# A change to a kernel

A Trainium2 kernel in raw Bass. Each change is traced through the code before it is run; then its result is given, and at the end why.

## The inputs

The reference program's inputs, by name, type and shape:

~~~text
x: float32 [2048, 256]
adj: float32 [2048, 2048]
L0_gnn_weight: float32 [256, 256]
L2_gnn_Wq: float32 [256, 256]
L2_gnn_bq: float32 [256]
L2_gnn_Wk: float32 [256, 256]
L2_gnn_bk: float32 [256]
L2_gnn_Wv: float32 [256, 256]
L2_gnn_bv: float32 [256]
L3_gnn_Wks: float32 [8, 256, 64]
L3_gnn_Wqs: float32 [8, 256, 64]
L3_gnn_Wvs: float32 [8, 256, 64]
L3_gnn_Wo: float32 [8, 64, 256]
~~~

## The kernel

This version passes the check below. Parts that the changes do not touch are left out, as marked.

~~~python
import concourse.bass as bass
from concourse import mybir
from contextlib import ExitStack
F32 = mybir.dt.float32
F32R = mybir.dt.float32r
I32 = mybir.dt.int32
ALU = mybir.AluOpType
ACT = mybir.ActivationFunctionType
AX = mybir.AxisListType
P = 128
N = 2048
D = 256
TILES = N // P
DC = D // P
BLK = 512
CHUNKS = N // BLK
SUB = BLK // P
HELD = 4
HEADS = 8
KD = 64
HK = HEADS * KD
LN_EPS = 1e-5
EDGE_EPS = 1e-12
ATT_SCALE = float(D) ** -0.5
HEAD_SCALE = float(KD) ** -0.5
IDENTITY_BIAS = 0.01
MASK_VAL = 1e16
LOWEST = -3.0e38
Z_LAG = 3
FLAG_STEPS = 10
NORMS_BOUND = (1e8 / (D * HEAD_SCALE)) ** 2
def active(t, lag, count=TILES):
    return not isinstance(t, int) or lag <= t < count + lag
def wait(eng, sem, value):
    if not isinstance(value, int) or value > 0:
        eng.wait_ge(sem, value)
def own_instruction(eng, held):
    eng.sem_inc(held, 1)
def over_tiles(eng, step, lag=0, count=TILES, peel=2, slots=2, tail=0):
    for t in range(peel):
        step(t, t % slots)
    with eng.Fori(peel // slots, (count - tail) // slots) as group:
        for s in range(slots):
            step(group * slots + s, s)
    for t in range(count - tail, count + lag):
        step(t, t % slots)
def loaded(t, s, slots=2):
    return (t - s) * (16 // slots) + 16
def tile_cols(t):
    return bass.ds(t * P, P)
def f32(ap):
    return ap.bitcast(F32)
def build(nc, x, xT, adj, adjT, adj_diag, w0, wqT, bq, wkT, bk, wvT, bv, hwk, hwq, hwv, hwvT, hwo, hwo_rows,
          ident_in, out):
    with ExitStack() as ctx:
        def sb(name, shape, dt=F32):
            return ctx.enter_context(nc.sbuf_tensor(name, shape, dt))
        def sem(name):
            return ctx.enter_context(nc.semaphore(name))
        X = sb("X", [P, TILES, D])
        with nc.sbuf_tensor("XT_low", [P, N], F32) as heads, \
                nc.sbuf_tensor("wv_hi", [P, DC, D + 2], F32R) as wv_hi, \
                nc.sbuf_tensor("wv_lo", [P, DC, D + 2], F32R) as wv_lo:
            pass
        XT = sb("XT", [P, DC, N])
        opA_hi = sb("opA_hi", [P, TILES, D], F32R)
        opA_lo = sb("opA_lo", [P, TILES, D], F32R)
        with nc.sbuf_tensor("opB_hi", [P, TILES, D], F32R) as opB_hi, \
                nc.sbuf_tensor("opB_lo", [P, TILES, D], F32R) as opB_lo, \
                nc.sbuf_tensor("edges", [P, CHUNKS, BLK], F32R) as edges:
# ... lines 71 to 90 left out
        wvo_sb = sb("wvo_sb", [P, DC, D])
# ... lines 92 to 97 left out
        with nc.sbuf_tensor("sign_out", [P, N], mybir.dt.bfloat16) as sign_out:
# ... lines 99 to 123 left out
        xn = sb("xn", [P, 2, D])
# ... lines 125 to 128 left out
        xT_tile = sb("xT_tile", [P, 2, DC, P])
# ... lines 130 to 135 left out
        y3 = vf
# ... lines 137 to 143 left out
        psum = ctx.enter_context(nc.psum_tensor("psum", [P, 8, BLK], F32))
        wide = psum[:, 0:CHUNKS, :]
        bank = [psum[:, CHUNKS + i, :] for i in range(4)]
# ... lines 147 to 152 left out
        held_rows_out = psum[0:1, CHUNKS:CHUNKS + 2, :]
        held_rows = xn[0:1, 0, :].rearrange("p (w i) -> p w i", w=2)
        held_columns = bank[0][:, 0:2]
        edges_flat = edges[:, :, :].rearrange("p q n -> p (q n)")
        xw_out = [bank[(v + 2) % 4][:, 0:D] for v in range(4)]
        wvo_out = [bank[3][:, c * D:(c + 1) * D] for c in range(DC)]
        totals = bank[2][0:1, 0:4]
        acc_weighted = [wide[:, s, 0:D] for s in range(2)]
        rc_out = [wide[:, 2 + s, 0:P] for s in range(2)]
        inc = [incidences[:, k, :] for k in range(2)]
        HALF = N // 2
        xT_out1 = bank[0][:, 0:D].rearrange("p (c q) -> p c q", c=DC)
        value_out = bank[2][:, 0:D + 2]
        wq_rows_out, wk_rows_out = (bank[k][:, :].rearrange("p (k d) -> p k d", k=DC) for k in (0, 2))
        m_out = bank[1][:, :].rearrange("p (c d) -> p c d", c=DC)
        fold_columns = bank[3][:, 0:8]
        q_first = [bank[3][:, o * D:(o + 1) * D] for o in range(DC)]
        q_out = bank[3][:, 0:D]
        xT_out2 = bank[3][:, D:2 * D].rearrange("p (c q) -> p c q", c=DC)
        attended = bank[2][:, 0:D]
        mixed = bank[2][:, D:2 * D]
        ident_in_sem, x_in = sem("ident_in"), [sem(f"x_in{k}") for k in range(2)]
        xT_in, w_in, stage_vo_in, stage_qk_in = (sem(n) for n in ("xT_in", "w_in", "stage_vo_in", "stage_qk_in"))
        row_in = [sem(f"row_in{s}") for s in range(4)]
        row_summed, row_counted = sem("row_summed"), sem("row_counted")
        held_lo_done, held_summed, held_row, held_column, held_taken = (
            sem(n) for n in ("held_lo", "held_summed", "held_row", "held_column", "held_taken"))
        dve_held, pe_held = sem("dve_held"), sem("pe_held")
        consts, ones_ready, ident_ready = sem("consts"), sem("ones_ready"), sem("ident_ready")
        xw_done, wvo_ps, wvo_ready = sem("xw_done"), sem("wvo_ps"), sem("wvo_ready")
        norms_done, degree_step, flag_step = sem("norms_done"), sem("degree_step"), sem("flag_step")
        deg1_done, dinv_done, rcount_done = sem("deg1_done"), sem("dinv_done"), sem("rcount_done")
        z_hi, z_lo, totals_done = sem("z_hi"), sem("z_lo"), sem("totals_done")
        def named(prefix, names):
            return {n: sem(f"{prefix}_{n}") for n in names.split()}
        L0 = named("l0", "in0 in1 hi lo chunk_used acc branch y stats mv veps rstd xn")
        F = named("fold", "rows_ps wq_rows wk_rows m_ps hi lo columns")
        L1 = named("l1", "in0 in1 rc_diag rc_ps heads inc acc y stats mv veps rstd xn rows "
                         "signs xT_ps xT_hi xT_lo keys value_ps row_part value_hi value_lo")
        L2 = named("l2", "in0 in1 q_ps q_hi q_lo scores masked mx nmax exp tr_ps w_hi w_lo attended "
                         "rsum y stats mv veps rstd xn rows xT_ps xT xT_all mixed "
                         "y3 stats3 mv3 veps3 rstd3 out stored0 stored1")
        G = named("l3", "weights key_ps key_hi key_lo value_ps value_hi value_lo adj_in q_ps qf q_hi q_lo "
# ... lines 196 to 211 left out
        def needed(eng):
            eng.wait_ge(flag_step, FLAG_STEPS)
            return eng.value_load(flag_int[0:1, 0:1], min_val=0, max_val=2 * N * N + 1) >= 1
        def heads_and_tiles(eng, per_head, per_tile):
            with eng.Fori(0, HEADS) as h:
                per_head(h)
                with eng.Fori(0, TILES) as t:
                    per_tile(h * TILES + t, t)
        def operand_tiles(t, s):
            if not isinstance(t, int) or t > HELD + 2:
                return [(t - Z_LAG, (s - Z_LAG) % 4)]
            return [(v, v) for v in {HELD: (0,), HELD + 1: (1,), HELD + 2: (2, 3)}.get(t, ())]
        def next_split(t, s):
            if not isinstance(t, int) or HELD + 2 <= t < TILES:
                return [(t - HELD, s, q) for q in range(CHUNKS)]
            return [(0, 0, q) for q in range(CHUNKS)] if t == 0 else [None] * CHUNKS
        def late_split(t):
            return [(1, 1, q) for q in range(CHUNKS) if t == q + 1] if isinstance(t, int) else []
        def score_order(u):
            return (0, 2, 1, 3) if isinstance(u, int) and u == 0 else range(CHUNKS)
        def next_pair(t, s):
            return t + 1 if s == 1 and active(t, 1, TILES - 2) else None
        block = ctx.enter_context(nc.Block())
        later_weights = ((wqT_sb[:, :, :], wqT), (wkT_sb[:, :, :], wkT), (wvT_sb[:, :, :], wvT),
                         (bq_sb[:, :], bq), (bk_sb[:, :], bk), (bv_sb[:, :], bv), (diag[:, :], adj_diag))
        @block.sync
        def _(sp):
            def rows(t, s):
                wait(sp, row_summed, t - 3)
                wait(sp, row_counted, t - 3)
                held = isinstance(t, int) and t < HELD
                sp.dma_start(row_slot[s], (adjT if held else adj)[tile_cols(t), :]).then_inc(row_in[s], 16)
            over_tiles(sp, rows, peel=4, slots=4)
            def blocks0(n, s):
                if isinstance(n, int) and n < 2:
                    sp.wait_ge(row_summed, TILES - 3 + n)
# ... lines 248 to 259 left out
            def blocks1(t, s):
                if isinstance(t, int) and t < 2:
                    sp.wait_ge(L0["lo"], (TILES - HELD - 1 + t) * CHUNKS)
                wait(sp, L1["inc"], (t - 1) * 2)
                wait(sp, L1["signs"], t - 1)
                sp.dma_start(raw[:, s, :], adjT[tile_cols(t), :]).then_inc(L1[f"in{s}"], 16)
            over_tiles(sp, blocks1)
            def attention(t, s):
                if active(t, 4):
                    u = t - 4
                    sp.wait_ge(L2["out"], u + 1)
                    sp.dma_start(out[tile_cols(u), :], out_tile[:, s, :]).then_inc(L2[f"stored{s}"], 16)
                if active(t, 0):
                    if isinstance(t, int) and t < 2:
                        sp.wait_ge(L1["inc"], (TILES - 1 + t) * 2)
                        sp.wait_ge(L1["signs"], TILES - 1 + t)
                    wait(sp, L2["tr_ps"], (t - 1) * CHUNKS)
                    sp.dma_start(raw[:, s, :], adj[tile_cols(t), :]).then_inc(L2[f"in{s}"], 16)
# ... lines 278 to 281 left out
                def weights(h):
                    sp.wait_ge(G["added"], h * TILES + 1)
                    for dst, src in ((head_wq, hwq), (head_wk, hwk), (head_wv, hwv)):
                        sp.dma_start(dst, src.rearrange("p (c h k) -> p c h k", c=DC, h=HEADS)[:, :, h, :])\
                            .then_inc(G["weights"], 16)
                    sp.dma_start(head_wo, hwo_rows[bass.ds(h * KD, KD), :]).then_inc(G["weights"], 16)
                def adjacency(n, t):
                    sp.wait_ge(G["taken"], n + 1)
                    sp.dma_start(adj_sb, adj[tile_cols(t), :]).then_inc(G["adj_in"], 16)
# ... lines 291 to 299 left out
        def _(pool):
# ... lines 301 to 306 left out
            def degree(t, s):
                one = bass.ds(t, 1)
                if isinstance(t, int) and t < HELD:
                    pool.wait_ge(held_taken, t + 1)
                else:
                    pool.wait_ge(row_summed, t + 1)
                nc.gpsimd.tensor_tensor(deg1[:, one], deg[:, one], ones[:, 0:1], ALU.add).then_inc(deg1_done, 1)
                pool.wait_ge(deg1_done, t + 1)
                nc.gpsimd.tensor_tensor(dinv[:, one], deg1[:, one], minus_half[:, 0:1], ALU.pow)\
                    .then_inc(dinv_done, 1)
# ... lines 317 to 320 left out
            def norm_scale(L, t, s):
                pool.wait_ge(L["mv"], t + 1)
                nc.gpsimd.tensor_tensor(veps[:, s, :], mv[:, s, 1:2], ln_eps[:, :], ALU.add).then_inc(L["veps"], 1)
                pool.wait_ge(L["veps"], t + 1)
                nc.gpsimd.tensor_tensor(rstd[:, s, :], veps[:, s, :], minus_half[:, 0:1], ALU.pow)\
                    .then_inc(L["rstd"], 1)
            def keep_rows(L, t, s):
                pool.wait_ge(L["xn"], t + 1)
                if L is L1:
                    nc.gpsimd.tensor_tensor(X2[:, t, :], xn[:, s, :], bv_sb[:, :], ALU.add).then_inc(L["rows"], 1)
                else:
                    nc.gpsimd.tensor_copy(X[:, t, :], xn[:, s, :]).then_inc(L["rows"], 1)
            def step0(t, s):
                norm_scale(L0, t, s)
            over_tiles(pool, step0)
            def step1(t, s):
                if active(t, 0):
                    norm_scale(L1, t, s)
                    keep_rows(L1, t, s)
                if active(t, 1):
                    w = t - 1
                    pool.wait_ge(L1["xT_hi"], w + 1)
                    nc.gpsimd.tensor_copy(keyT_hi[:, :, tile_cols(w)], xT_hi[:, 1 - s, :, :]).then_inc(L1["keys"], 1)
                    pool.wait_ge(L1["xT_lo"], w + 1)
                    nc.gpsimd.tensor_copy(keyT_lo[:, :, tile_cols(w)], xT_lo[:, 1 - s, :, :]).then_inc(L1["keys"], 1)
            pool.wait_ge(w_in, 16 * len(later_weights))
            over_tiles(pool, step1, lag=1)
            def step2(t, s):
                if active(t, 0):
                    norm_scale(L2, t, s)
                    keep_rows(L2, t, s)
                if active(t, 1):
                    u = t - 1
                    pool.wait_ge(L2["mv3"], u + 1)
                    nc.gpsimd.tensor_tensor(veps3[:, :], mv3[:, 1:2], ln_eps[:, :], ALU.add)\
                        .then_inc(L2["veps3"], 1)
                    pool.wait_ge(L2["veps3"], u + 1)
                    nc.gpsimd.tensor_tensor(rstd3[:, :], veps3[:, :], minus_half[:, 0:1], ALU.pow)\
                        .then_inc(L2["rstd3"], 1)
                if active(t, 0):
                    pool.wait_ge(L2["xT"], t + 1)
                    nc.gpsimd.tensor_copy(XT[:, :, tile_cols(t)], xT_tile[:, s, :, :]).then_inc(L2["xT_all"], 1)
            over_tiles(pool, step2, lag=1)
            with pool.If(needed(pool)):
                with pool.Fori(0, TILES) as t:
                    pool.wait_ge(G["mv"], t + 1)
                    nc.gpsimd.tensor_tensor(veps3[:, :], mv3[:, 1:2], ln_eps[:, :], ALU.add).then_inc(G["veps"], 1)
                    pool.wait_ge(G["veps"], t + 1)
                    nc.gpsimd.tensor_tensor(rstd3[:, :], veps3[:, :], minus_half[:, 0:1], ALU.pow)\
                        .then_inc(G["rstd"], 1)
        @block.scalar
        def _(act):
# ... lines 373 to 379 left out
            def degree(t, s):
# ... lines 381 to 388 left out
                if isinstance(t, int) and t == HELD - 1:
                    act.wait_ge(wvo_ps, DC)
                    for c in range(DC):
                        nc.scalar.activation(wvo_sb[:, c, :], wvo_out[c], ACT.Copy).then_inc(wvo_ready, 1)
                    act.wait_ge(ident_in_sem, 16)
                    nc.scalar.activation(ident_r[:, :], ident[:, :], ACT.Copy).then_inc(ident_ready, 1)
# ... lines 395 to 399 left out
            def head_diagonal(t, s):
                wait(act, L1["rc_ps"], t - 1)
                nc.scalar.activation(diag_rc[:, s, :], ident[:, :], ACT.Copy, scale=rcount[:, bass.ds(t, 1)])\
                    .then_inc(L1["rc_diag"], 1)
            over_tiles(act, degree, lag=Z_LAG, peel=8, slots=4)
            act.wait_ge(row_summed, TILES)
            def weight_norms():
                act.wait_ge(L1["signs"], 4)
                act.wait_ge(stage_qk_in, 32)
                for s in range(2):
                    wait(act, norms_done, s)
                    nc.scalar.activation(sign_out[:, 0:HK * DC], stage[:, s, :], ACT.Square,
                                         accum_out=sums[:, 1 + s:2 + s]).then_inc(norms_done, 1)
                act.wait_ge(norms_done, 2)
            def split_hi(L, t, s, q):
                if q == 0:
                    act.wait_ge(L[f"in{s}"], loaded(t, s))
                wait(act, L["chunk_used"], (t - 1) * CHUNKS + q + 1)
                nc.scalar.activation(part_hi[:, q, :], raw[:, s, q * BLK:(q + 1) * BLK], ACT.Copy)\
                    .then_inc(L["hi"], 1)
# ... lines 420 to 444 left out
            def fold_hi():
                act.wait_ge(F["m_ps"], 1)
                nc.scalar.activation(m_hi[:, :, :], m_out, ACT.Copy, scale=ATT_SCALE / 2).then_inc(F["hi"], 1)
                nc.scalar.activation(wv_hi[:, :, 0:D], wvT_sb[:, :, :], ACT.Copy).then_inc(F["hi"], 1)
                nc.scalar.activation(wv_hi[:, :, D:D + 2], fold_columns[:, 0:4].rearrange("p (c k) -> p c k", c=DC),
                                     ACT.Copy).then_inc(F["hi"], 1)
                nc.scalar.activation(q_bias[:, :], fold_columns[:, 4:6], ACT.Copy, scale=ATT_SCALE / 2)\
                    .then_inc(F["columns"], 1)
                nc.scalar.activation(row_bias[:, :], fold_columns[:, 6:7], ACT.Copy).then_inc(F["columns"], 1)
            fold_hi()
            def queries_hi(t, o, q_ps):
                act.wait_ge(L2["q_ps"], t + o + 1)
                wait(act, L2["scores"], t * CHUNKS)
                nc.scalar.activation(q_hi[:, o, :], q_ps, ACT.Identity, bias=q_bias[:, o:o + 1])\
                    .then_inc(L2["q_hi"], 1)
# ... lines 460 to 477 left out
                    if q == 3 and active(t, 2):
                        v = t - 2
                        act.wait_ge(L1["xT_ps"], v + 1)
                        wait(act, L1["value_ps"], v - 1)
                        wait(act, L1["keys"], (v - 1) * 2)
                        nc.scalar.activation(xT_hi[:, s, :, :], xT_out1, ACT.Copy).then_inc(L1["xT_hi"], 1)
                if isinstance(t, int) and t == 3:
                    weight_norms()
            over_tiles(act, step1, lag=3, peel=4, tail=2)
            def weights_hi(u, q):
                act.wait_ge(L2["tr_ps"], u * CHUNKS + q + 1)
                wait(act, L2["attended"], (u - 1) * CHUNKS + q + 1)
                nc.scalar.activation(part_hi[:, q, :], bank[q % 2][:, :], ACT.Copy).then_inc(L2["w_hi"], 1)
            def step2(t, s):
                pair = next_pair(t, s)
                if active(t, 1):
                    for q in range(CHUNKS - 1):
                        weights_hi(t - 1, q)
                if active(t, 2):
                    u = t - 2
                    act.wait_ge(L2["xT_ps"], u + 1)
                    wait(act, L2["mixed"], u - 1)
                    wait(act, L2["xT_all"], u - 1)
                    nc.scalar.activation(xT_tile[:, s, :, :], xT_out2, ACT.Copy).then_inc(L2["xT"], 1)
                if active(t, 1):
                    weights_hi(t - 1, CHUNKS - 1)
                if pair is not None:
                    queries_hi(pair, 0, q_out)
                if active(t, 0):
                    act.wait_ge(L2["nmax"], t + 1)
                    wait(act, L2["rsum"], t - 1)
                    nc.scalar.activation(raw[:, s, :], raw[:, s, :], ACT.Exp, bias=nmax[:, s, :],
                                         accum_out=wsum[:, s, :]).then_inc(L2["exp"], 1)
                if pair is not None:
                    queries_hi(pair, 1, q_out)
            over_tiles(act, step2, lag=2, peel=4, tail=2)
            with act.If(needed(act)):
                def head_operands(h):
                    act.wait_ge(G["key_ps"], h + 1)
                    nc.scalar.activation(head_key_hi, head_key_out, ACT.Copy).then_inc(G["key_hi"], 1)
                    act.wait_ge(G["value_ps"], h + 1)
                    for k in range(2):
                        nc.scalar.activation(head_value_hi[:, k * TILES // 2:(k + 1) * TILES // 2, :],
                                             head_value_out[k], ACT.Copy).then_inc(G["value_hi"], 1)
                def tile(n, t):
                    act.wait_ge(G["qf"], n + 1)
                    nc.scalar.activation(head_q_hi, head_qf, ACT.Copy).then_inc(G["q_hi"], 1)
                    act.wait_ge(G["mx"], 2 * n + 2)
                    nc.scalar.activation(scores_sb, scores_sb, ACT.Exp, bias=nmax[:, 0, :],
                                         accum_out=wsum[:, 0, :]).then_inc(G["exp"], 1)
                    for q in range(CHUNKS):
                        act.wait_ge(G["tr_ps"], n * CHUNKS + q + 1)
                        nc.scalar.activation(part_hi[:, q, :], bank[q % 2][:, :], ACT.Copy).then_inc(G["w_hi"], 1)
                    act.wait_ge(G["head_t_ps"], n + 1)
                    nc.scalar.activation(head_T, head_T_out, ACT.Copy).then_inc(G["head_t"], 1)
                heads_and_tiles(act, head_operands, tile)
        @block.vector
        def _(dve):
            def held_to_row(r):
                dve.wait_ge(held_summed, r + 1)
                nc.vector.tensor_reduce(out=held_rows, in_=held_rows_out.rearrange("p w (k i) -> p w i k", i=P),
                                        axis=AX.X, op=ALU.add).then_inc(held_row, 1)
            def held_to_columns(r):
                dve.wait_ge(held_column, r + 1)
                nc.vector.tensor_copy(deg_count[:, :, r], held_columns).then_inc(held_taken, 1)
# ... lines 543 to 569 left out
            def split_lo(L, t, s, q):
                dve.wait_ge(L["hi"], t * CHUNKS + q + 1)
                nc.vector.tensor_tensor(part_lo[:, q, :], raw[:, s, q * BLK:(q + 1) * BLK], f32(part_hi[:, q, :]),
                                        ALU.subtract).then_inc(L["lo"], 1)
            def statistics(L, u, b):
                dve.wait_ge(L["y"], u + 1)
                nc.vector.bn_stats(stats[:, b, :], ysum[:, b, :]).then_inc(L["stats"], 1)
                dve.wait_ge(L["stats"], u + 1)
                wait(dve, L["rstd"], u - 1)
                own_instruction(dve, dve_held)
                nc.vector.bn_aggr(mv[:, b, :], stats[:, b, :]).then_inc(L["mv"], 1)
            def norm(L, u, b):
                dve.wait_ge(L["rstd"], u + 1)
                if L is not L0:
                    wait(dve, L["rows"], u - 1)
                normed = X[:, u, :] if L is L0 else xn[:, b, :]
                nc.vector.tensor_scalar(normed, ysum[:, b, :], mv[:, b, 0:1], rstd[:, b, :],
                                        ALU.subtract, ALU.mult).then_inc(L["xn"], 1)
            def incidence(t, s, k):
                cols = slice(k * HALF, (k + 1) * HALF)
                part = raw[:, s, cols]
                if k == 0:
                    dve.wait_ge(L1[f"in{s}"], loaded(t, s))
                    dve.wait_ge(L1["rc_ps"], t + 1)
                nc.vector.scalar_tensor_tensor(
                    heads[:, cols].rearrange("p (j i) -> p j i", i=P), part.rearrange("p (j i) -> p j i", i=P), 0.0,
                    rc_out[s].rearrange("p (o i) -> p o i", o=1).broadcast_to([P, HALF // P, P]),
                    ALU.is_gt, ALU.mult).then_inc(L1["heads"], 1)
                dve.wait_ge(L1["heads"], t * 2 + k + 1)
                nc.vector.tensor_tensor(inc[s][:, cols], part, heads[:, cols], ALU.add).then_inc(L1["inc"], 1)
            def step0(t, s):
                for q, chunk in enumerate(next_split(t, s)):
# ... lines 602 to 607 left out
                if active(t, 1):
# ... lines 609 to 618 left out
                    dve.wait_ge(L0["branch"], u + 1)
                    nc.vector.tensor_tensor(ysum[:, b, :], branch[:, :], X[:, u, :], ALU.add).then_inc(L0["y"], 1)
                    statistics(L0, u, b)
                for chunk in late_split(t):
# ... lines 623 to 631 left out
            dve.wait_ge(degree_step, 2)
            nc.vector.tensor_tensor(edge_deg[:, :], head_sum[:, :], deg[:, :], ALU.add).then_inc(degree_step, 1)
            dve.wait_ge(degree_step, 3)
            nc.vector.reciprocal(redge[:, :], edge_deg[:, :]).then_inc(degree_step, 1)
            dve.wait_ge(w_in, 16 * len(later_weights))
            def full_edges():
# ... lines 638 to 647 left out
                dve.wait_ge(flag_step, 4)
                nc.vector.tensor_scalar(signs[:, :], signs[:, :], float(N), None, ALU.add).then_inc(flag_step, 1)
                dve.wait_ge(flag_step, 5)
                nc.vector.reduce_sum(sums[:, 0:1], signs[:, :], axis=AX.X).then_inc(flag_step, 1)
            def mask_scores(u, b, n, q):
                dve.wait_ge(L2["scores"], u * CHUNKS + n + 1)
                own_instruction(dve, dve_held)
                part = raw[:, b, q * BLK:(q + 1) * BLK]
                nc.vector.tensor_tensor_reduce(out=part, in0=wide[:, q, :], in1=part, scale=2.0,
                                               scalar=LOWEST, op0=ALU.add, op1=ALU.max,
                                               accum_out=mx[:, q:q + 1]).then_inc(L2["masked"], 1)
            def queries_lo(t, o, q_ps):
                dve.wait_ge(L2["q_hi"], t + o + 1)
                nc.vector.scalar_tensor_tensor(q_lo[:, o, :], q_ps, q_bias[:, o:o + 1], f32(q_hi[:, o, :]),
                                               ALU.add, ALU.subtract).then_inc(L2["q_lo"], 1)
            def values_fold_lo():
                dve.wait_ge(F["hi"], 3)
                dve.wait_ge(F["columns"], 2)
                nc.vector.tensor_tensor(wv_lo[:, :, 0:D], wvT_sb[:, :, :], f32(wv_hi[:, :, 0:D]), ALU.subtract)\
                    .then_inc(F["lo"], 1)
                nc.vector.tensor_tensor(wv_lo[:, :, D:D + 2], fold_columns[:, 0:4].rearrange("p (c k) -> p c k", c=DC),
                                        f32(wv_hi[:, :, D:D + 2]), ALU.subtract).then_inc(F["lo"], 1)
            def queries_fold_lo():
                nc.vector.scalar_tensor_tensor(m_lo[:, :, :], m_out, ATT_SCALE / 2, f32(m_hi[:, :, :]),
                                               ALU.mult, ALU.subtract).then_inc(F["lo"], 1)
            def step1(t, s):
# ... lines 674 to 705 left out
                if active(t, 1):
                    b, u = 1 - s, t - 1
                    dve.wait_ge(L1["acc"], u + 1)
                    nc.vector.scalar_tensor_tensor(ysum[:, b, :], acc_weighted[b], redge[:, bass.ds(u, 1)],
                                                   X[:, u, :], ALU.mult, ALU.add).then_inc(L1["y"], 1)
                    statistics(L1, u, b)
            over_tiles(dve, step1, lag=3, peel=4)
            def needs_general_path():
                dve.wait_ge(totals_done, 1)
                nc.vector.tensor_copy(flag[0:1, 0:4], totals).then_inc(flag_step, 1)
                dve.wait_ge(flag_step, 7)
                nc.vector.tensor_tensor(flag[0:1, 4:5], flag[0:1, 1:2], flag[0:1, 2:3], ALU.mult)\
                    .then_inc(flag_step, 1)
                dve.wait_ge(flag_step, 8)
                nc.vector.tensor_scalar(flag[0:1, 5:6], flag[0:1, 4:5], NORMS_BOUND, None, ALU.is_ge)\
                    .then_inc(flag_step, 1)
                dve.wait_ge(flag_step, 9)
                nc.vector.tensor_tensor(flag_int[0:1, :], flag[0:1, 0:1], flag[0:1, 5:6], ALU.add)\
                    .then_inc(flag_step, 1)
            def weights_lo(u, q):
                dve.wait_ge(L2["w_hi"], u * CHUNKS + q + 1)
                nc.vector.tensor_tensor(part_lo[:, q, :], bank[q % 2][:, :], f32(part_hi[:, q, :]),
                                        ALU.subtract).then_inc(L2["w_lo"], 1)
            def layer2_sum(u, b):
                dve.wait_ge(L2["attended"], (u + 1) * CHUNKS)
                dve.wait_ge(L2["exp"], u + 1)
                nc.vector.reciprocal(rsum[:, :], wsum[:, b, :]).then_inc(L2["rsum"], 1)
                dve.wait_ge(L2["rsum"], u + 1)
                nc.vector.scalar_tensor_tensor(ysum[:, b, :], attended, rsum[:, :], X2[:, u, :],
                                               ALU.mult, ALU.add).then_inc(L2["y"], 1)
            def layer3_sum(u, b):
                dve.wait_ge(L2["mixed"], u + 1)
                wait(dve, L2["out"], u)
                nc.vector.tensor_tensor(y3[:, :], mixed, xn[:, b, :], ALU.add).then_inc(L2["y3"], 1)
                dve.wait_ge(L2["y3"], u + 1)
                nc.vector.bn_stats(stats3[:, :], y3[:, :]).then_inc(L2["stats3"], 1)
                dve.wait_ge(L2["stats3"], u + 1)
                own_instruction(dve, dve_held)
                nc.vector.bn_aggr(mv3[:, :], stats3[:, :]).then_inc(L2["mv3"], 1)
            def layer3_norm(u, b):
                dve.wait_ge(L2["rstd3"], u + 1)
                wait(dve, L2[f"stored{b}"], (u - b) * 8)
                nc.vector.tensor_scalar(out_tile[:, b, :], y3[:, :], mv3[:, 0:1], rstd3[:, :],
                                        ALU.subtract, ALU.mult).then_inc(L2["out"], 1)
            def row_shift(u, b):
                dve.wait_ge(L2["masked"], (u + 1) * CHUNKS)
                wait(dve, L2["exp"], u - 1)
                nc.vector.reduce_max(nmax[:, b, :], mx[:, :], axis=AX.X).then_inc(L2["mx"], 1)
                dve.wait_ge(L2["mx"], u + 1)
                part = row_part[:, bass.ds(u, 1)]
                nc.vector.scalar_tensor_tensor(nmax[:, b, :], part, nmax[:, b, :], part,
                                               ALU.subtract, ALU.subtract).then_inc(L2["nmax"], 1)
            def step2(t, s):
                pair = next_pair(t, s)
                if isinstance(t, int) and t == 0:
                    mask_scores(0, 0, CHUNKS - 1, CHUNKS - 1)
                    row_shift(0, 0)
                    return
                if isinstance(t, int) and t == 1:
                    needs_general_path()
                if active(t, 2):
                    layer2_sum(t - 2, s)
                    statistics(L2, t - 2, s)
                if active(t, 1):
                    weights_lo(t - 1, 0)
                if active(t, 2):
                    norm(L2, t - 2, s)
                if active(t, 3):
                    layer3_sum(t - 3, 1 - s)
                if active(t, 1):
                    weights_lo(t - 1, 1)
                if active(t, 0):
                    dve.wait_ge(L2[f"in{s}"], loaded(t, s))
                    wait(dve, L2["mx"], t)
                    mask_scores(t, s, 0, 0)
                    mask_scores(t, s, 1, 1)
                if active(t, 3):
                    layer3_norm(t - 3, 1 - s)
                if active(t, 1):
                    weights_lo(t - 1, 2)
                if active(t, 0):
                    mask_scores(t, s, 2, 2)
                if active(t, 1):
                    weights_lo(t - 1, 3)
                if active(t, 0):
                    mask_scores(t, s, 3, 3)
                    row_shift(t, s)
                if pair is not None:
                    for o in range(DC):
                        queries_lo(pair, o, q_out)
            over_tiles(dve, step2, lag=3, peel=4, tail=2)
            with dve.If(needed(dve)):
# ... lines 798 to 806 left out
                def head_operands(h):
                    dve.wait_ge(G["key_hi"], h + 1)
                    nc.vector.tensor_tensor(head_key_lo, head_key_out.rearrange("p q n -> p (q n)"), f32(head_key_hi),
                                            ALU.subtract).then_inc(G["key_lo"], 1)
                    dve.wait_ge(G["value_hi"], h * 2 + 2)
                    for k in range(2):
                        part = slice(k * TILES // 2, (k + 1) * TILES // 2)
                        nc.vector.tensor_tensor(head_value_lo[:, part, :], head_value_out[k],
                                                f32(head_value_hi[:, part, :]), ALU.subtract)\
                            .then_inc(G["value_lo"], 1)
                def tile(n, t):
# ... lines 818 to 824 left out
                    dve.wait_ge(G["penalty"], 2 * n + 1)
                    nc.vector.tensor_scalar(adj_sb, adj_sb, -1.0, 1.0, ALU.mult, ALU.add).then_inc(G["penalty"], 1)
                    dve.wait_ge(G["scores"], n + 1)
                    dve.wait_ge(G["penalty"], 2 * n + 2)
                    nc.vector.scalar_tensor_tensor(scores_sb, adj_sb, -MASK_VAL,
                                                   wide[:, :, :].rearrange("p q n -> p (q n)"),
                                                   ALU.mult, ALU.add).then_inc(G["taken"], 1)
                    dve.wait_ge(G["taken"], n + 2)
                    on_diagonal = scores_sb[:, tile_cols(t)]
                    nc.vector.scalar_tensor_tensor(on_diagonal, ident[:, :], IDENTITY_BIAS, on_diagonal,
                                                   ALU.mult, ALU.add).then_inc(G["masked"], 1)
                    dve.wait_ge(G["masked"], n + 1)
                    nc.vector.reduce_max(nmax[:, 1, :], scores_sb, axis=AX.X).then_inc(G["mx"], 1)
                    dve.wait_ge(G["mx"], 2 * n + 1)
# ... lines 839 to 847 left out
                    nc.vector.tensor_scalar(head_padded[:, 0:KD], head_attended, rsum[:, :], None, ALU.mult)\
                        .then_inc(G["head"], 1)
                    dve.wait_ge(G["mixed"], n + 1)
                    nc.vector.tensor_tensor(X[:, t, :], X[:, t, :], head_mixed, ALU.add).then_inc(G["added"], 1)
                heads_and_tiles(dve, head_operands, tile)
                dve.wait_ge(G["added"], HEADS * TILES + 1)
# ... lines 854 to 867 left out
        def _(pe):
# ... lines 869 to 881 left out
            def held_turn(r):
                pe.wait_ge(held_row, r + 1)
                for w in range(2):
                    last = nc.tensor.matmul(held_columns[:, w:w + 1], held_rows[:, w, :], ones[0:1, 0:1],
                                            start=True, stop=True)
                last.then_inc(held_column, 1)
            def transformed(v):
                wait(pe, z_lo, v - 3)
                if v == 1:
                    pe.wait_ge(wvo_ready, DC)
                if v == 2:
                    pe.wait_ge(held_taken, HELD)
                for c in range(DC):
                    last = nc.tensor.matmul(xw_out[v % 4], XT[:, c, v * P:(v + 1) * P], w0_sb[:, c, :],
                                            start=c == 0, stop=c == DC - 1)
                last.then_inc(xw_done, 1)
# ... lines 898 to 930 left out
            def weighted_sum(t, s, q):
                pe.wait_ge(L0["lo"], t * CHUNKS + q + 1)
                for k in range(SUB):
                    j = q * SUB + k
                    hi, lo = (part[:, q, k * P:(k + 1) * P] for part in (part_hi, part_lo))
                    nc.tensor.matmul(acc_weighted[s], hi, opA_hi[:, j, :], start=j == 0, stop=False)
                    nc.tensor.matmul(acc_weighted[s], hi, opA_lo[:, j, :], start=False, stop=False)
                    last = nc.tensor.matmul(acc_weighted[s], lo, opA_hi[:, j, :], start=False, stop=False)
                last.then_inc(L0["chunk_used"], 1)
            def head_columns(t, s):
                pe.wait_ge(L1["rc_diag"], t + 1)
                wait(pe, L1["heads"], (t - 1) * 2)
                nc.tensor.matmul(rc_out[s], ones[:, :], diag_rc[:, s, :], start=True, stop=True)\
                    .then_inc(L1["rc_ps"], 1)
            def incidence_sum(t, s, q):
                if q % 2 == 0:
                    pe.wait_ge(L1["inc"], t * 2 + q // 2 + 1)
                for k in range(SUB):
                    j = q * SUB + k
                    last = nc.tensor.matmul(acc_weighted[s], inc[s][:, j * P:(j + 1) * P], X[:, j, :],
                                            start=j == 0, stop=j == TILES - 1)
                if q == CHUNKS - 1:
                    last.then_inc(L1["acc"], 1)
            def fold_rows():
                pe.wait_ge(w_in, 16 * len(later_weights))
                for rows_out, wT in ((wq_rows_out, wqT_sb), (wk_rows_out, wkT_sb)):
                    for k in range(DC):
                        for c in range(DC):
                            last = nc.tensor.transpose(rows_out[:, k, c * P:(c + 1) * P], wT[:, c, k * P:(k + 1) * P],
                                                       ident[:, :])
                    last.then_inc(F["rows_ps"], 1)
# ... lines 962 to 979 left out
            def step0(t, s):
                if isinstance(t, int) and t < HELD:
                    return
                pe.wait_ge(L0["branch"], t - HELD + 1 if isinstance(t, int) and t < HELD + 2 else t - 1)
                for q in range(CHUNKS):
                    weighted_sum(t - HELD, s, q)
# ... lines 986 to 995 left out
            def queries(t, o, q_ps):
                wait(pe, L2["q_lo"], t + o)
                cols, pair = slice(o * P, (o + 1) * P), bass.ds(t * P, 2 * P)
                for c in range(DC):
                    nc.tensor.matmul(q_ps, m_hi[:, c, cols], keyT_hi[:, c, pair], start=c == 0, stop=False)
                    nc.tensor.matmul(q_ps, m_hi[:, c, cols], keyT_lo[:, c, pair], start=False, stop=False)
                    last = nc.tensor.matmul(q_ps, m_lo[:, c, cols], keyT_hi[:, c, pair],
                                            start=False, stop=c == DC - 1)
                last.then_inc(L2["q_ps"], 1)
            def scores(u, s, q):
                for c in range(DC):
                    keys, cols = slice(q * BLK, (q + 1) * BLK), slice(s * P, (s + 1) * P)
                    nc.tensor.matmul(wide[:, q, :], q_hi[:, c, cols], keyT_hi[:, c, keys], start=c == 0, stop=False)
                    nc.tensor.matmul(wide[:, q, :], q_hi[:, c, cols], keyT_lo[:, c, keys], start=False, stop=False)
                    last = nc.tensor.matmul(wide[:, q, :], q_lo[:, c, cols], keyT_hi[:, c, keys],
                                            start=False, stop=c == DC - 1)
                last.then_inc(L2["scores"], 1)
            def values(v, b):
                pe.wait_ge(L1["xT_lo"], v + 1)
                wait(pe, L1["value_lo"], v)
                if isinstance(v, int) and v == 0:
                    pe.wait_ge(F["lo"], 2)
                for c in range(DC):
                    nc.tensor.matmul(value_out, xT_hi[:, b, c, :], wv_hi[:, c, :], start=c == 0, stop=False)
                    nc.tensor.matmul(value_out, xT_hi[:, b, c, :], wv_lo[:, c, :], start=False, stop=False)
                    last = nc.tensor.matmul(value_out, xT_lo[:, b, c, :], wv_hi[:, c, :],
                                            start=False, stop=c == DC - 1)
                last.then_inc(L1["value_ps"], 1)
            def step1(t, s):
# ... lines 1025 to 1030 left out
                for q in range(CHUNKS):
# ... lines 1032 to 1047 left out
                    if active(t, 0):
# ... lines 1049 to 1052 left out
                        if isinstance(t, int) and t == 0:
                            pe.wait_ge(L0["xn"], (q + 1) * SUB)
                        incidence_sum(t, s, q)
                        if q == CHUNKS - 1 and active(t, 0, TILES - 2):
# ... lines 1057 to 1059 left out
                    if q == 2 and active(t, 1):
                        v = t - 1
                        pe.wait_ge(L1["xn"], v + 1)
                        wait(pe, L1["xT_lo"], v)
                        for c in range(DC):
# ... lines 1065 to 1070 left out
            def transpose_weights(v, b, q):
                if q == 0:
                    pe.wait_ge(L2["exp"], v + 1)
                wait(pe, L2["w_lo"], v * CHUNKS + q - 1)
                for k in range(SUB):
                    j = q * SUB + k
                    last = nc.tensor.transpose(bank[q % 2][:, k * P:(k + 1) * P],
                                               raw[:, b, j * P:(j + 1) * P], ident[:, :])
                last.then_inc(L2["tr_ps"], 1)
            def attend(v, q):
                if q == 0:
                    wait(pe, L2["y"], v)
                    wait(pe, L2["y3"], v - 1)
                pe.wait_ge(L2["w_lo"], v * CHUNKS + q + 1)
                for k in range(SUB):
                    j = q * SUB + k
                    hi, lo = (part[:, q, k * P:(k + 1) * P] for part in (part_hi, part_lo))
                    nc.tensor.matmul(attended, hi, opA_hi[:, j, :], start=j == 0, stop=False)
                    nc.tensor.matmul(attended, hi, opA_lo[:, j, :], start=False, stop=False)
                    last = nc.tensor.matmul(attended, lo, opA_hi[:, j, :], start=False, stop=j == TILES - 1)
                last.then_inc(L2["attended"], 1)
            def transpose_rows(u, b, queries_read):
                pe.wait_ge(L2["xn"], u + 1)
                wait(pe, L2["xT"], u)
                pe.wait_ge(L2["q_lo"], queries_read)
                for c in range(DC):
                    last = nc.tensor.transpose(xT_out2[:, c, :], xn[:, b, c * P:(c + 1) * P], ident[:, :])
                last.then_inc(L2["xT_ps"], 1)
            def mix(u, b):
                pe.wait_ge(L2["xT"], u + 1)
                wait(pe, L2["y3"], u)
                pe.wait_ge(L2["y"], u + 1)
                for c in range(DC):
                    last = nc.tensor.matmul(mixed, xT_tile[:, b, c, :], wvo_sb[:, c, :],
                                            start=c == 0, stop=c == DC - 1)
                last.then_inc(L2["mixed"], 1)
            def score_chunk(t, s, q):
                pe.wait_ge(L2["masked"], (t - 1) * CHUNKS + q + 1)
                scores(t, s, q)
            def step2(t, s):
                if isinstance(t, int) and t == 0:
                    return
                pair = next_pair(t, s)
                scored, weighed = active(t, 0), active(t, 1)
                first = isinstance(t, int) and t == 1
                if first:
                    pe.wait_ge(flag_step, 6)
                    pe.wait_ge(norms_done, 2)
                    nc.tensor.matmul(totals, ones[:, 0:1], sums[:, :], start=True, stop=True)\
                        .then_inc(totals_done, 1)
                    score_chunk(t, s, 0)
                    score_chunk(t, s, 1)
                if weighed:
                    transpose_weights(t - 1, 1 - s, 0)
                    transpose_weights(t - 1, 1 - s, 1)
                if scored and s == 0:
                    pe.wait_ge(L2["q_lo"], t + DC)
                if scored and not first:
                    score_chunk(t, s, 0)
                    score_chunk(t, s, 1)
                if weighed:
                    transpose_weights(t - 1, 1 - s, 2)
                if scored:
                    score_chunk(t, s, 2)
                if active(t, 2):
                    all_read = t + 2 - s if scored else TILES
                    transpose_rows(t - 2, s, min(all_read, TILES) if isinstance(t, int) else all_read)
                if weighed:
                    transpose_weights(t - 1, 1 - s, 3)
                if scored:
                    score_chunk(t, s, 3)
                if pair is not None:
                    wait(pe, L2["xT"], t - 1)
                    queries(pair, 0, q_out)
                if active(t, 2):
                    mix(t - 2, s)
                if weighed:
                    if first:
                        pe.wait_ge(flag_step, 7)
                    attend(t - 1, 0)
                    attend(t - 1, 1)
                if pair is not None:
                    queries(pair, 1, q_out)
                if weighed:
                    attend(t - 1, 2)
                    attend(t - 1, 3)
            over_tiles(pe, step2, lag=2, peel=4, tail=2)
            with pe.If(needed(pe)):
                def head_operands(h):
                    pe.wait_ge(G["added"], h * TILES + 1)
                    pe.wait_ge(G["weights"], h * 64 + 64)
                    for q in range(CHUNKS):
                        for c in range(DC):
                            last = nc.tensor.matmul(head_key_out[:, q, :], head_wk[:, c, :],
                                                    XT[:, c, q * BLK:(q + 1) * BLK], start=c == 0, stop=c == DC - 1)
                    last.then_inc(G["key_ps"], 1)
                    for j in range(TILES):
                        for c in range(DC):
                            last = nc.tensor.matmul(head_value_out[j // 8][:, j % 8, :], XT[:, c, j * P:(j + 1) * P],
                                                    head_wv[:, c, :], start=c == 0, stop=c == DC - 1)
                    last.then_inc(G["value_ps"], 1)
# ... lines 1172 to 1174 left out
                def tile(n, t):
# ... lines 1176 to 1209 left out
                    nc.tensor.matmul(head_mixed, head_T[0:KD, :], head_wo, start=True, stop=True)\
                        .then_inc(G["mixed"], 1)
                heads_and_tiles(pe, head_operands, tile)
def kernel(x, adj, L0_gnn_weight, L2_gnn_Wq, L2_gnn_bq, L2_gnn_Wk, L2_gnn_bk, L2_gnn_Wv, L2_gnn_bv,
# ... lines 1214 to 1218 left out
    def chunked(w):
        w = np.asarray(w)
        return w.reshape(-1, P, w.shape[1]).transpose(1, 0, 2)
    def heads_side_by_side(w):
        return np.asarray(w).transpose(1, 0, 2).reshape(D, HK)
# ... lines 1224 to 1243 left out
    args = {name: nc.dram_tensor(f"{name}_dram", a.shape, mybir.dt.from_np(a.dtype), kind="ExternalInput").ap()
            for name, a in arrays.items()}
    out = nc.dram_tensor("out_dram", (N, D), F32, kind="ExternalOutput").ap()
# ... lines 1247 to 1250 left out
~~~

## The check

Each version is built for the chip and then run in the instruction-level simulator with its race detector on. The run must end, and the outputs must be finite and agree with the reference within bounds. A version can fail by a data race, a semaphore race, a deadlock, NaN or inf, wrong values, a read of memory that it has not written, or a refusal by the build. The simulator fills memory that was never written with NaN and refuses most reads of bytes that still belong to an earlier tile.

## Change 1, to the kernel above

~~~diff
--- before.py
+++ after.py
@@ -171,6 +171,7 @@
         xT_out2 = bank[3][:, D:2 * D].rearrange("p (c q) -> p c q", c=DC)
         attended = bank[2][:, 0:D]
         mixed = bank[2][:, D:2 * D]
+        mixed_late = wide[:, 0, 0:D]
         ident_in_sem, x_in = sem("ident_in"), [sem(f"x_in{k}") for k in range(2)]
         xT_in, w_in, stage_vo_in, stage_qk_in = (sem(n) for n in ("xT_in", "w_in", "stage_vo_in", "stage_qk_in"))
         row_in = [sem(f"row_in{s}") for s in range(4)]
@@ -229,6 +230,8 @@
             return [(1, 1, q) for q in range(CHUNKS) if t == q + 1] if isinstance(t, int) else []
         def score_order(u):
             return (0, 2, 1, 3) if isinstance(u, int) and u == 0 else range(CHUNKS)
+        def mixed_out(u):
+            return mixed_late if isinstance(u, int) and u == TILES - 2 else mixed
         def next_pair(t, s):
             return t + 1 if s == 1 and active(t, 1, TILES - 2) else None
         block = ctx.enter_context(nc.Block())
@@ -490,8 +493,9 @@
                 nc.scalar.activation(part_hi[:, q, :], bank[q % 2][:, :], ACT.Copy).then_inc(L2["w_hi"], 1)
             def step2(t, s):
                 pair = next_pair(t, s)
+                last = isinstance(t, int) and t == TILES
                 if active(t, 1):
-                    for q in range(CHUNKS - 1):
+                    for q in range(CHUNKS if last else CHUNKS - 1):
                         weights_hi(t - 1, q)
                 if active(t, 2):
                     u = t - 2
@@ -499,7 +503,7 @@
                     wait(act, L2["mixed"], u - 1)
                     wait(act, L2["xT_all"], u - 1)
                     nc.scalar.activation(xT_tile[:, s, :, :], xT_out2, ACT.Copy).then_inc(L2["xT"], 1)
-                if active(t, 1):
+                if active(t, 1) and not last:
                     weights_hi(t - 1, CHUNKS - 1)
                 if pair is not None:
                     queries_hi(pair, 0, q_out)
@@ -736,7 +740,7 @@
             def layer3_sum(u, b):
                 dve.wait_ge(L2["mixed"], u + 1)
                 wait(dve, L2["out"], u)
-                nc.vector.tensor_tensor(y3[:, :], mixed, xn[:, b, :], ALU.add).then_inc(L2["y3"], 1)
+                nc.vector.tensor_tensor(y3[:, :], mixed_out(u), xn[:, b, :], ALU.add).then_inc(L2["y3"], 1)
                 dve.wait_ge(L2["y3"], u + 1)
                 nc.vector.bn_stats(stats3[:, :], y3[:, :]).then_inc(L2["stats3"], 1)
                 dve.wait_ge(L2["stats3"], u + 1)
@@ -763,6 +767,24 @@
                     return
                 if isinstance(t, int) and t == 1:
                     needs_general_path()
+                if isinstance(t, int) and t == TILES:
+                    weights_lo(t - 1, 0)
+                    layer3_sum(t - 3, 1 - s)
+                    weights_lo(t - 1, 1)
+                    layer2_sum(t - 2, s)
+                    statistics(L2, t - 2, s)
+                    weights_lo(t - 1, 2)
+                    norm(L2, t - 2, s)
+                    weights_lo(t - 1, 3)
+                    layer3_norm(t - 3, 1 - s)
+                    return
+                if isinstance(t, int) and t == TILES + 1:
+                    layer3_sum(t - 3, 1 - s)
+                    layer2_sum(t - 2, s)
+                    statistics(L2, t - 2, s)
+                    norm(L2, t - 2, s)
+                    layer3_norm(t - 3, 1 - s)
+                    return
                 if active(t, 2):
                     layer2_sum(t - 2, s)
                     statistics(L2, t - 2, s)
@@ -1101,15 +1123,30 @@
                 wait(pe, L2["y3"], u)
                 pe.wait_ge(L2["y"], u + 1)
                 for c in range(DC):
-                    last = nc.tensor.matmul(mixed, xT_tile[:, b, c, :], wvo_sb[:, c, :],
+                    last = nc.tensor.matmul(mixed_out(u), xT_tile[:, b, c, :], wvo_sb[:, c, :],
                                             start=c == 0, stop=c == DC - 1)
                 last.then_inc(L2["mixed"], 1)
             def score_chunk(t, s, q):
                 pe.wait_ge(L2["masked"], (t - 1) * CHUNKS + q + 1)
                 scores(t, s, q)
+            def last_attends():
+                v, b = TILES - 1, (TILES - 1) % 2
+                transpose_weights(v, b, 2)
+                attend(v, 0)
+                transpose_weights(v, b, 3)
+                attend(v, 1)
+                transpose_rows(v - 1, 1 - b, TILES)
+                attend(v, 2)
+                pe.wait_ge(L2["masked"], TILES * CHUNKS)
+                mix(v - 1, 1 - b)
+                attend(v, 3)
             def step2(t, s):
                 if isinstance(t, int) and t == 0:
                     return
+                if isinstance(t, int) and t == TILES:
+                    last_attends()
+                    return
+                next_ready = isinstance(t, int) and t == TILES - 1
                 pair = next_pair(t, s)
                 scored, weighed = active(t, 0), active(t, 1)
                 first = isinstance(t, int) and t == 1
@@ -1152,7 +1189,11 @@
                 if pair is not None:
                     queries(pair, 1, q_out)
                 if weighed:
+                    if next_ready:
+                        transpose_weights(t, s, 0)
                     attend(t - 1, 2)
+                    if next_ready:
+                        transpose_weights(t, s, 1)
                     attend(t - 1, 3)
             over_tiles(pe, step2, lag=2, peel=4, tail=2)
             with pe.If(needed(pe)):
~~~

### Trace

1. Hunks in order.
   - `mixed_late = wide[:, 0, 0:D]` names PSUM bank 0, columns 0 to 255.
   - `mixed_out(u)` selects it for the Python integer u = 14 only.
   - ACT `step2` at t = 16 runs all four `weights_hi(15, q)` before the `xT_tile` copy (`w_hi`, `xT`, `part_hi`).
   - `layer3_sum` reads `mixed_out(u)`.
   - DVE `step2` has new orders for t = 16 and t = 17.
   - `mix` writes `mixed_out(u)`.
   - PE gets `last_attends()` at t = 16, which interleaves the transposes, attends, `transpose_rows` and `mix`.
   - PE at t = 15 moves `transpose_weights(15, 1, 0)` and `(15, 1, 1)` in among the attends of tile 14.

2. Which trips are integers? `over_tiles(pe, step2, lag=2, peel=4, tail=2)` peels t = 0..3, loops t = 4..13, and then runs t = 14..17 as integers; DVE with lag 3 reaches t = 18. So `mix(14)` comes at PE t = 16 and `layer3_sum(14)` at DVE t = 17, both with an integer u. Both therefore choose `mixed_late`, and writer and reader agree.

3. Is bank 0 of `wide` free when `mix(14)` writes it? Its last user is `mask_scores(15, 1, 0, 0)`. `pe.wait_ge(L2["masked"], TILES * CHUNKS)` waits for 64, meaning all sixteen tiles are masked. No later score chunk is issued. The reader waits for `mixed` 15. The operands are a PSUM output and one PSUM input on DVE, both legal. The general path's key writes wait for `G["added"]`, which follows on DVE. This access is ordered.

4. Would the interleaved `mix(14)` destroy the open group of `attend(15, *)`? The Trainium skill's PSUM page says that a first matmul clears the written bits of its whole bank in the quadrants it writes. `attended` is in `bank[2]` (bank 6) and `mixed_late` is in bank 0, so the clear does not reach the group.

5. PE t = 15, s = 1: `next_pair` returns None. After `mix(13, 1)` the queue is attend(14,0), attend(14,1), transpose(15,0), attend(14,2), transpose(15,1), attend(14,3). Can transpose(15,0) block? It waits for `exp` 16 and `w_lo` 59. ACT's exp(15) needs `nmax` 16, hence masked 64, hence score chunk 3 of tile 15, which PE issued earlier. It also needs `rsum` 14, from DVE t = 15. `w_lo` 59 is `weights_lo(14, 2)`, also in DVE t = 15. Nothing there needs attend(14,2).

6. Are transpose banks overwritten early? transpose(15,0) reuses `bank[0]` from (14,2): `w_lo` 59 covers its last reader. (15,1) waits for 60, (15,2) for 61 and (15,3) for 62, each covering the chunk two earlier. For `part_hi`, `weights_hi(15, q)` waits for `attended` 57+q, and `weights_lo` follows through `w_hi`. These slots are safe.

7. Deadlock at t = 16. PE: transpose(15,2) [`w_lo` 61], attend(15,0) [`y` 15, `y3` 14, `w_lo` 61], transpose(15,3) [62], attend(15,1) [62], transpose_rows(14) [`xn` 15], attend(15,2) [63], mix(14) [`xT` 15], attend(15,3) [64]. DVE: w_lo 61, y3 14, w_lo 62, y 15, statistics, w_lo 63, norm(14), w_lo 64, layer3_norm(13).
   - `y` 15 needs `attended` 60 from PE t = 15.
   - w_lo 63 needs only transpose(15,2).
   - w_lo 64 needs transpose(15,3), which stands behind attend(15,0); that needs events already passed.
   - norm(14) needs Pool's `rstd` 15; Pool at t = 13 needs mv3 13 and xT 14, both from trip 15.
   - ACT's `xT` 15 follows weights_hi(15,3), whose transpose precedes transpose_rows.

   The order has no cycle.

8. t = 17. DVE layer3_sum(14) needs `mixed` 15 and `out` 14 (layer3_norm(13) of t = 16); it reads bank 0 while attend(15,3) may write bank 6, a different bank. layer2_sum(15) waits for `attended` 64. PE's mix(15) waits for `y` 16 and `y3` 15 before writing bank 6. Pool at t = 14 and t = 15 receives mv3 14 and 15 in order. At t = 18 the old path runs layer3_sum(15) and layer3_norm(15). These counts hold.

9. The moved read at DVE t = 16: `layer3_sum(13)` now comes after `weights_lo(15, 0)` and before `layer2_sum(14)`. It reads `mixed` (u = 13), which is `bank[2][:, D:2 * D]`. Which PE writes to `bank[2]` may be in flight? `mix(13)` was issued before attend(14,0..3), and these write `attended = bank[2][:, 0:D]`, the same bank on all partitions. The old order ran `layer2_sum(14)` first, whose `dve.wait_ge(L2["attended"], (u + 1) * CHUNKS)` waits for 60, after every attend of tile 14. That wait formerly protected layer3_sum(13); now it comes later.

10. Does another wait cover it? Before layer3_sum(13), DVE has:
    - `mixed` 14, which precedes the attends;
    - `out` 13, DVE's own;
    - `w_hi` 61 inside weights_lo(15,0). This needs ACT's weights_hi(15,0), which waits for `tr_ps` 61 and `attended` 57.

    `tr_ps` 61 is transpose(15,0). The Trainium skill's TensorE page states that matmuls complete in program order, so attend(14,0) and attend(14,1) are finished. But attend(14,2) and attend(14,3) are queued after that transpose, and nothing DVE has seen covers them.

11. Does PE wait for the read instead? attend(14,2) waits only for `w_lo` 59 and attend(14,3) for `w_lo` 60, both given in DVE t = 15. The y3 wait sits in q == 0 of attend(14): `wait(pe, L2["y3"], v - 1)` is 13, meaning layer3_sum(12). The wait for `y3` 14 appears only in attend(15,0), after attend(14,3). So layer3_sum(13) is unordered with attend(14,2) and attend(14,3) in both directions.

12. Is the overlap likely in time? After transpose(15,0), PE has twelve matmuls, four transposes and twelve more matmuls. Meanwhile ACT copies one 512-column chunk, DVE subtracts it, and then DVE reads `mixed`. By the TensorE and errata cycle formulas the two paths are of similar length, around one to three microseconds, so the read plausibly lands inside the attends.

13. Does it matter that columns are disjoint? The Trainium skill's PSUM page says a TensorE write and a VectorE read of one bank and quadrant collide even at disjoint columns, with an error and wrong reads. The bytes do not overlap and the accumulation bits are unharmed, so a purely bytewise detector would see nothing; a bank conflict is nevertheless named as a data race by the check. The surrounding code guards this same pair elsewhere: `mix` waits for `y` although attended and mixed use different columns.

14. Remaining reads of bank 6: layer2_sum(14) after 60, with attend(15,0) held by `y` 15; no further overlap. In bank 7, transpose_rows(14) waits for xT 14 and no queries remain.

15. Weighing: addresses, counts and semaphore progress hold, and mixed_late is sound. The one fault is the bank 6 read by layer3_sum(13), moved ahead of the `attended` 60 wait, against attend(14,2) and attend(14,3). The forecast is a PSUM bank conflict, reported as a data race; the doubt is only whether the detector goes by bank.

Verdict before the run: it fails with a data race (chance of passing: 17 in 100).

### Result

The version failed with a data race.

~~~text
PsumBankConflict: PSUM bank conflict (core 0): DVE READ(psum) and the earlier PE WRITE(psum) both use PSUM bank 6, partitions 0-31, and nothing orders them: the earlier instruction is PE instruction #2821 and engine DVE is only synchronized with PE instructions through #2795.
Prior Instruction I-4540 :  PE Matmult out=[dt.float32@psum_set+3072:[[4096, 128], [1, 256]]] in=[dt.float32r@opA_hi_set+3840:[[4096, 128], [1, 256]], dt.float32r@part_hi_set+1920:[[2048, 128], [1, 128]]] start_tensor_calc=False stop_tensor_calc=False tile_size=(128, 128) tile_position=(0, 0) 
Current Instruction I-2415 : DVE TensorTensor wait:S[l2_out]>=13 out=[dt.float32@vf_set:[[256, 128], [1, 256]]] in=[dt.float32@psum_set+3328:[[4096, 128], [1, 256]], dt.float32@xn_set+256:[[512, 128], [1, 256]]] op=AluOpType.add  update:S[l2_y3]++1
~~~

## Trying a fix

Steps 9 to 11 found it: the read at `psum_set+3328` is `layer3_sum(13)`, and PE #2821, `opA_hi_set+3840` with `part_hi_set+1920`, is in `attend(14, 3)`, 26 past #2795, the end of `transpose(15, 0)`. DVE must have `attended` 60 before that read.

~~~diff
--- before.py
+++ after.py
@@ -770,4 +770,5 @@
                 if isinstance(t, int) and t == TILES:
                     weights_lo(t - 1, 0)
+                    dve.wait_ge(L2["attended"], (t - 1) * CHUNKS)
                     layer3_sum(t - 3, 1 - s)
                     weights_lo(t - 1, 1)
~~~

The wait for `attended` 60 puts all of tile 14's attends before the read, and `attend(15, 0)` already waits for `y3` 14. Tile 14's last attend needs only `w_lo` 60 and the moved transposes need `exp` 16, both from trip 15, so no cycle appears. The read at t = 17 is in bank 0, and that at t = 18 follows `attended` 64. A hidden fault in the other reordered tail steps is the remaining risk. Chance of passing: 90 in 100.

The patched version passed the check.

The run confirms that the wait for `attended` 60 closes the reported pair, and that the rest of the reordered tail passes with it; the patched version was not run on a chip. This cures the fault: the read now follows all attends of tile 14. It also holds the `weights_lo(15, 1)` behind the read, which by its own waits had to follow only `transpose(15, 1)`, until `attend(14, 3)` is done. No other printed place needs mending.

## Why change 1 failed

A TensorE write and a VectorE read in one bank and quadrant collide even at disjoint columns, says the PSUM page of the Trainium skill, so a chip is harmed whenever the two overlap (not run). Before the change, `layer2_sum(14)`, with its own wait for all attends of that tile, ran on DVE ahead of the read of `mixed`.

The trace in hindsight. The forecast was right. Steps 9 to 11 decided it. Recounted, 57 + q, 59, 60, 61 and `y3` 14 all hold. Step 15's doubt whether the detector goes by bank is settled: it does. Step 12's timing was an estimate; the message reports missing order, not a measured overlap. Step 7's freedom from deadlock is unproved for the failing version, which stopped first; the patched version, with one more wait, ran to the end. A false detail is in step 11, that the wait for `y3` 14 appears only in attend(15,0): `mix(14)` waits for it too, but later in PE's queue, so the conclusion stands.

To carry over. When an instruction that reads or writes PSUM is moved ahead of another on its engine, list the waits it used to inherit, and check every access by another engine to that bank in the same quadrants, at other columns too, that only those waits ordered.
